# A change to a kernel

A Trainium2 kernel in raw Bass. Each change is traced through the code before it is run; then its result is given, and at the end why.

## The inputs

From the reference program:

~~~python
kernel_name = 'mk_seq_postln_d1_jaxref_r8_92af12'
~~~

The reference program's inputs, by name, type and shape:

~~~text
L0_attn_x: float32 [8, 1024, 128]
L0_attn_gamma: float32 [128]
L0_attn_beta: float32 [128]
L0_attn_f_in_w: float32 [512, 128]
L0_attn_f_conv_w: float32 [256, 1, 4]
L0_attn_f_conv_b: float32 [256]
L0_attn_f_xproj_w: float32 [40, 256]
L0_attn_f_dt_w: float32 [256, 8]
L0_attn_f_dt_b: float32 [256]
L0_attn_f_A_log: float32 [256, 16]
L0_attn_f_D: float32 [256]
L0_attn_f_out_w: float32 [128, 256]
L0_attn_b_in_w: float32 [512, 128]
L0_attn_b_conv_w: float32 [256, 1, 4]
L0_attn_b_conv_b: float32 [256]
L0_attn_b_xproj_w: float32 [40, 256]
L0_attn_b_dt_w: float32 [256, 8]
L0_attn_b_dt_b: float32 [256]
L0_attn_b_A_log: float32 [256, 16]
L0_attn_b_D: float32 [256]
L0_attn_b_out_w: float32 [128, 256]
L0_ffn_Wg: float32 [128, 8]
L0_ffn_bg: float32 [8]
L0_ffn_W0: float32 [8, 128, 512]
L0_ffn_b0: float32 [8, 512]
L0_ffn_W1: float32 [8, 128, 512]
L0_ffn_b1: float32 [8, 512]
L0_ffn_W2: float32 [8, 512, 128]
L0_ffn_b2: float32 [8, 128]
~~~

## The kernel

This version passes the check below.

~~~python
from contextlib import ExitStack
import concourse.bass as bass
import numpy as np
from concourse import mybir
F32 = mybir.dt.float32
BF16 = mybir.dt.bfloat16
ALU = mybir.AluOpType
ACT = mybir.ActivationFunctionType
AX_X = mybir.AxisListType.X
EXP_LN_TABLES = "natural_log_exp_and_others"
B, L, D = 8, 1024, 128
P = 128
DI = 2 * D
NH = DI // P
N = 16
TAPS = 4
R = 8
CH = 512
NC = L // CH
BLK = L // P
CB = CH // P
NSEG = 2 * NC
STEPS = NSEG * N
E = 8
HID = 512
HB = HID // P
UNITS = NC * E
SUBS = UNITS * HB
EPS = 1e-5
NEG = -3.0e38
BC = 2 * N
XR = 3 * BC + R
DIRS = ("f_", "b_")
PREPARE = {0: ("u", 0), 1: ("u", 1), 2: ("conv", 0), 8: ("xdbl", 0), 9: ("rest", 0),
           10: ("dt", 0), 11: ("dt", 1), 12: ("low", 0), 13: ("dtu", 0)}
Z_SLOTS = {6: 1, 23: 2, 38: 3, 53: 0}
FINISH = {1: ("gate", 0), 2: ("turn", 0), 3: ("turn", 1), 4: ("out", 0), 5: ("residual", 0)}
NEXT_NORM = {17: ("stats", 0), 18: ("spread", 0), 20: ("normal", 0), 29: ("xnT", 0), 30: ("xnT", 1),
             45: ("xnT", 2), 46: ("xnT", 3)}
ROUTE = {6: ("stats", 1), 7: ("spread", 1), 8: ("normal", 1), 9: ("x1T", 0), 10: ("logits", 0), 11: ("best", 0),
         12: ("comb", 0), 13: ("combT", 0), 14: ("b2", 0)}
SECOND = ("x1T", "combT", "b2")
OUT_NORM = {61: ("stats", 2), 62: ("spread", 2), 63: ("normal", 2)}
FFN_FROM = 11
def slot_events(k):
    def at(step):
        return step // STEPS, step % STEPS
    seg, local = divmod(k, N)
    u, r = divmod(k - FFN_FROM, 3)
    events = [("replicate", *at(k + 2)), ("decay", *at(k + 2))]
    hidden = [("hidden", -1, u * HB + j) for j in ((), (0, 1), (2, 3))[r] if 0 <= u < UNITS]
    events += hidden
    events += [("drive", *at(k + 1)), ("scan", 0, k), ("sum", *at(k - 2))]
    if r == 0 and 0 <= u < UNITS:
        events.append(("early", -1, u))
    tiles = []
    if local in FINISH:
        name, i = FINISH[local]
        tiles.append((name, (seg - 1) // NSEG, (seg - 1) % NSEG, i))
    if local in PREPARE:
        name, i = PREPARE[local]
        tiles.append((name, (seg + 1) // NSEG, (seg + 1) % NSEG, i))
        if name == "dt" and i == 0:
            tiles.append(("mid", (seg + 1) // NSEG, (seg + 1) % NSEG, 0))
    for table, off in ((NEXT_NORM, 1), (ROUTE, -1), (OUT_NORM, -1)):
        if k in table:
            tiles.append((table[k][0], off, 0, table[k][1]))
    events += tiles
    for du, j in ((), ((-1, 2), (-1, 3)), ((0, 0), (0, 1)))[r]:
        if 0 <= u + du < UNITS:
            events.append(("down", -1, (u + du) * HB + j))
    events += [("product",) + e[1:] for e in hidden]
    if r == 1 and 0 <= u - 1 < UNITS:
        events.append(("add", -1, u - 1))
    later = [(e[0], e[1], e[2], 1) for e in tiles if e[0] in SECOND]
    if r == 0 and 0 <= u < UNITS:
        events.append(("gates", -1, u))
    if k in Z_SLOTS:
        s = Z_SLOTS[k]
        later += [("z", 0 if s else 1, s, 0), ("z", 0 if s else 1, s, 1)]
    return events + later
ITERATION = [e for k in range(STEPS) for e in slot_events(k)]
SCRATCH_TILES = ("u", "z", "xdbl", "dt", "turn", "out", "xnT", "x1T", "logits", "combT", "b2")
LINKS = {"conv": TAPS - 1, "spread": 2, "normal": 4, "stats": 0, "best": 12, "comb": 5}
def events_of(b):
    return [e for e in ITERATION if not isinstance(b, int) or 0 <= b + e[1] < B]
def before(b, count):
    if isinstance(b, int):
        return sum(count(i) for i in range(-1, b))
    return before(1, count) + (b - 1) * count(1)
def tiles_of(b):
    return [e for e in events_of(b) if e[0] in SCRATCH_TILES]
def norms_of(b):
    return [e for e in events_of(b) if e[0] == "spread"]
def iterations(eng, do, loaded):
    do(-1)
    do(0)
    eng.wait_ge(*loaded)
    with eng.Fori(1, B - 1) as b:
        do(b)
    do(B - 1)
    do(B)
FFN = [("g", HB * e[2] + j) if e[0] == "gates" else ("h", e[2]) for e in ITERATION
       if e[0] in ("gates", "hidden") for j in range(HB if e[0] == "gates" else 1)]
FFN_AT = {t: i for i, t in enumerate(FFN)}
assert len(FFN) == 2 * SUBS
def build(nc, a, out):
    x_rows = a["x"].rearrange("b (c p) d -> b p c d", p=P)
    out_rows = out.rearrange("b (c p) d -> b p c d", p=P)
    with ExitStack() as ctx:
        def sb(name, shape, dt=F32):
            return ctx.enter_context(nc.sbuf_tensor(name, shape, dt))
        def psum(name, shape, dt=F32):
            return ctx.enter_context(nc.psum_tensor(name, shape, dt))
        def sem(name):
            return ctx.enter_context(nc.semaphore(name))
        ident = sb("ident", [P, P])
        flip = sb("flip", [P, P])
        pick = sb("pick", [3 * BC, BC, P], BF16)
        prio = sb("prio", [P, E])
        in_w = sb("in_w", [P, 2, 2 * DI])
        conv_w = sb("conv_w", [P, 2, NH, TAPS])
        conv_b = sb("conv_b", [P, 2, NH])
        xproj = sb("xproj", [P, 2, NH, XR])
        dt_w = sb("dt_w", [XR, 2, DI])
        dt_b = sb("dt_b", [P, 2, NH])
        a_log = sb("a_log", [P, 2, NH, N])
        a_exp = sb("a_exp", [P, 2, NH, N])
        a_neg = sb("a_neg", [P, 2, NH, N])
        d_skip = sb("d_skip", [P, 2, NH])
        out_w = sb("out_w", [P, 2, NH, D])
        gamma = sb("gamma", [P, 1])
        beta = sb("beta", [P, 1])
        wg = sb("wg", [P, E])
        bg = sb("bg", [P, E])
        w0 = sb("w0", [P, E, HID])
        w1 = sb("w1", [P, E, HID])
        w2 = sb("w2", [P, E, HB, D])
        b0 = sb("b0", [P, E, HB])
        b1 = sb("b1", [P, E, HB])
        b2 = sb("b2", [E, D])
        xn = sb("xn", [P, BLK, D])
        res = sb("res", [P, BLK, D])
        stats = sb("stats", [P, BLK, 6])
        mean = sb("mean", [P, BLK])
        apart = sb("apart", [P, BLK])
        rstd = sb("rstd", [P, BLK])
        var = sb("var", [P, BLK])
        newton = sb("newton", [P, BLK])
        xnT = sb("xnT", [P, 2, L])
        u_pad = sb("u_pad", [P, NH, TAPS - 1 + L])
        uc = sb("uc", [P, NH, CH])
        gate = sb("gate", [P, 2, CB, DI])
        parts = sb("parts", [3 * BC, 2, CH], BF16)
        rest = sb("rest", [P, CH])
        dt_low = rest
        mid = sb("mid", [3 * BC, CH], BF16)
        dt = sb("dt", [P, 2, NH, CH])
        dtu = sb("dtu", [P, 2, NH, CH])
        du = sb("du", [P, NH, CH])
        decay = sb("decay", [P, 4, NH, CH])
        c_rep = sb("c_rep", [P, 4, CH])
        drive = sb("drive", [P, 2, NH, CH])
        state = sb("state", [P, 4, NH, CH])
        last = sb("last", [P, N, NH])
        one = sb("one", [P, NH])
        y_turn = du
        x1 = sb("x1", [P, BLK, D])
        x1T = sb("x1T", [P, L])
        logits = sb("logits", [P, BLK, E])
        work = sb("work", [P, BLK, E])
        first = sb("first", [P, BLK, E])
        second = sb("second", [P, BLK, E])
        comb = sb("comb", [P, BLK, E])
        m1 = sb("m1", [P, BLK])
        m2 = sb("m2", [P, BLK])
        vmax = sb("vmax", [P, BLK])
        gap = sb("gap", [P, BLK])
        ratio = sb("ratio", [P, BLK])
        wsum = sb("wsum", [P, BLK])
        weight1 = sb("weight1", [P, BLK])
        weight2 = sb("weight2", [P, BLK])
        combT = uc[0:E].rearrange("e h t -> e (h t)")
        g_act = sb("g_act", [P, 2, HB, CH])
        hg = sb("hg", [P, 2, CH])
        b_rep = psum("b_rep", [P, 2, CH])
        scratch = psum("scratch", [P, CH])
        y_acc = psum("y_acc", [P, CB, DI])
        ffn_in = psum("ffn_in", [P, 2, CH])
        ffn_out = psum("ffn_out", [P, CB, D])
        mamba_loaded, ffn_loaded = sem("mamba_loaded"), sem("ffn_loaded")
        x_loaded, res_loaded, rows_ready, stored = (sem(n) for n in ("x_loaded", "res_loaded", "rows_ready", "stored"))
        a_ready, one_ready, pad_ready = sem("a_ready"), sem("one_ready"), sem("pad_ready")
        stats_ready, var_ready, log_ready, root_ready = sem("stats_ready"), sem("var_ready"), sem("log_ready"), sem("root_ready")
        scratch_ready, scratch_free, chain = sem("scratch_ready"), sem("scratch_free"), sem("chain")
        xn_ready, conv_ready, uc_ready = sem("xn_ready"), sem("conv_ready"), sem("uc_ready")
        hi_ready, rest_ready, mid_ready, parts_ready = sem("hi_ready"), sem("rest_ready"), sem("mid_ready"), sem("parts_ready")
        exp_ready, soft_ready, dt_ready = sem("exp_ready"), sem("soft_ready"), sem("dt_ready")
        dtu_ready, du_ready = sem("dtu_ready"), sem("du_ready")
        b_ready, c_ready, c_copied = sem("b_ready"), sem("c_ready"), sem("c_copied")
        decay_ready, drive_ready, scan_ready = sem("decay_ready"), sem("drive_ready"), sem("scan_ready")
        summed_rows = sem("summed_rows")
        last_ready, ch_ready, summed, gated = sem("last_ready"), sem("ch_ready"), sem("summed"), sem("gated")
        x1_ready, gap_ready, ratio_ready, comb_ready = (
            sem(n) for n in ("x1_ready", "gap_ready", "ratio_ready", "comb_ready"))
        tile_ready, g_ready, hg_ready, hg_used, unit_added = (
            sem(n) for n in ("tile_ready", "g_ready", "hg_ready", "hg_used", "unit_added"))
        def wait(eng, s, value):
            if not (isinstance(value, int) and value <= 0):
                eng.wait_ge(s, value)
        def tile_count(b, tile):
            return before(b, lambda i: len(tiles_of(i))) + tiles_of(b).index(tile) + 1
        def tile_wait(eng, b, tile):
            wait(eng, scratch_ready, tile_count(b, tile))
        def left_wait(eng, b, tile):
            wait(eng, scratch_free, tile_count(b, tile))
        def last_count(b, k):
            s, n = divmod(k, N)
            d, c = divmod(s, NC)
            return b * 2 * (NC - 1) * N + (d * (NC - 1) + c) * N + n + 1
        mamba_loads = [
            (ident[:], a["ident"]), (flip[:], a["flip"]), (pick[:], a["pick"]), (prio[:], a["prio"]),
            (gamma[:], a["gamma"].rearrange("(p o) -> p o", o=1)), (beta[:], a["beta"].rearrange("(p o) -> p o", o=1)),
        ]
        for i, d in enumerate(DIRS):
            mamba_loads += [
                (in_w[:, i, :], a[d + "in_w"]),
                (conv_w[:, i], a[d + "conv_w"].rearrange("(h p) t -> p h t", p=P)),
                (conv_b[:, i], a[d + "conv_b"]),
                (dt_w[3 * BC:XR, i, :], a[d + "dt_w"]),
                (dt_b[:, i], a[d + "dt_b"]),
                (a_log[:, i], a[d + "A_log"].rearrange("(h p) n -> p h n", p=P)),
                (d_skip[:, i], a[d + "D"]),
                (out_w[:, i], a[d + "out_w"].rearrange("(h p) d -> p h d", p=P)),
                (xproj[:, i, :, 3 * BC:XR], a[d + "xproj_w"][:, 0:R].rearrange("(h p) r -> p h r", p=P)),
            ]
            for c in range(3):
                mamba_loads.append((xproj[:, i, :, c * BC:(c + 1) * BC],
                                    a[d + "xproj_w"][:, R:R + BC].rearrange("(h p) r -> p h r", p=P)))
        ffn_loads = [
            (wg[:], a["Wg"]), (bg[:], a["bg"].rearrange("(o e) -> o e", o=1).to_broadcast([P, E])),
            (w0[:], a["W0"].rearrange("e d h -> d e h")), (w1[:], a["W1"].rearrange("e d h -> d e h")),
            (w2[:], a["W2"].rearrange("e (j p) d -> p e j d", p=P)),
            (b0[:], a["b0"]), (b1[:], a["b1"]),
            (b2[:], a["b2"]),
        ]
        block = ctx.enter_context(nc.Block())
        @block.sync
        def _(sp):
            sp.sem_inc(stored, 16)
            sp.dma_start(xn[:], x_rows[0]).then_inc(x_loaded, 16)
            for dst, src in mamba_loads:
                sp.dma_start(dst, src).then_inc(mamba_loaded, 16)
            sp.dma_start(res[:], x_rows[0]).then_inc(res_loaded, 16)
            for dst, src in ffn_loads:
                sp.dma_start(dst, src).then_inc(ffn_loaded, 16)
            for b in range(-1, B + 1):
                if 0 < b < B:
                    sp.wait_ge(x1_ready, b)
                    sp.dma_start(res[:], x_rows[b]).then_inc(res_loaded, 16)
                if b + 2 < B:
                    tile_wait(sp, b, ("xnT", 1, 0, 2 * NC - 1))
                    sp.dma_start(xn[:], x_rows[b + 2]).then_inc(x_loaded, 16)
                if b > 0:
                    sp.wait_ge(rows_ready, b)
                    sp.dma_start(out_rows[b - 1], x1[:]).then_inc(stored, 16)
            sp.wait_ge(stored, 16 * (B + 1))
        @block.tensor
        def _(pe):
            claimed = []
            def claim(b, c_step=None):
                if not claimed or claimed[-1][0] == "C":
                    ahead = c_step if c_step is not None else 0 if b < 0 else B * STEPS
                    wait(pe, c_copied, claimed[-1][1] if claimed else ahead)
                if not claimed or claimed[-1][0] != "C":
                    mine = len([t for t in claimed if t[0] != "C"])
                    wait(pe, scratch_free, before(b, lambda i: len(tiles_of(i))) + mine)
                claimed.append(("tile",) if c_step is None else ("C", c_step + 1))
            def replicate(b, q, k):
                s, n = divmod(k, N)
                if n == 0:
                    wait(pe, parts_ready, q * NSEG + s + 1)
                wait(pe, drive_ready, q * STEPS + k - 1)
                pe.matmul(b_rep[:, k % 2, :], pick[:, n, :], parts[:, s % 2, :],
                          start=True, stop=True).then_inc(b_ready, 1)
                claim(b, q * STEPS + k)
                pe.matmul(scratch[:], pick[:, N + n, :], parts[:, s % 2, :],
                          start=True, stop=True).then_inc(c_ready, 1)
            def sum_states(b, q, k):
                s, n = divmod(k, N)
                if n == 0:
                    wait(pe, gated, q * NSEG + s)
                    wait(pe, du_ready, q * NSEG + s + 1)
                    for i in range(CB):
                        for h in range(NH):
                            pe.matmul(y_acc[:, i, h * P:(h + 1) * P], du[:, h, i * P:(i + 1) * P], ident[:],
                                      start=(i % 2 == 0 and h == 0), stop=False, is_transpose=True,
                                      skip_group_check=True)
                wait(pe, ch_ready, q * STEPS + k + 1)
                for i in range(CB):
                    for h in range(NH):
                        mm = pe.matmul(y_acc[:, i, h * P:(h + 1) * P], state[:, k % 4, h, i * P:(i + 1) * P],
                                       ident[:], start=False, stop=(n == N - 1), is_transpose=True,
                                       skip_group_check=True)
                mm.then_inc(summed, 1)
            def scratch_tile(b, q, name, s, i):
                d, c = divmod(s, NC)
                if name == "xnT":
                    if i == 0:
                        wait(pe, xn_ready, q + 1)
                    claim(b)
                    d, g = divmod(i, NC)
                    for j in range(CB):
                        r = g * CB + j
                        mm = pe.transpose(scratch[:, j * P:(j + 1) * P], xn[:, (BLK - 1 - r) if d else r, :],
                                          (flip if d else ident)[:])
                elif name == "u":
                    claim(b)
                    mm = pe.matmul(scratch[:], in_w[:, d, i * P:(i + 1) * P], xnT[:, d, c * CH:(c + 1) * CH],
                                   start=True, stop=True)
                elif name == "z":
                    claim(b)
                    for j in range(2):
                        t0 = c * CH + (2 * i + j) * P
                        mm = pe.matmul(scratch[:, j * DI:(j + 1) * DI], xnT[:, d, t0:t0 + P],
                                       in_w[:, d, DI:2 * DI], start=True, stop=True)
                elif name == "xdbl":
                    wait(pe, uc_ready, q * NSEG + s + 1)
                    claim(b)
                    for h in range(NH):
                        mm = pe.matmul(scratch[0:XR, :], xproj[:, d, h, :], uc[:, h, :], start=(h == 0),
                                       stop=(h == NH - 1))
                elif name == "dt":
                    if i == 0:
                        wait(pe, hi_ready, q * NSEG + s + 1)
                    claim(b)
                    mm = pe.matmul(scratch[:], dt_w[3 * BC:XR, d, i * P:(i + 1) * P], dt_low[3 * BC:XR, :],
                                   start=True, stop=True)
                elif name == "turn":
                    if i == 0:
                        wait(pe, gated, q * NSEG + s + 1)
                    claim(b)
                    for j in range(CB):
                        at = CB - 1 - j if d else j
                        mm = pe.transpose(scratch[:, at * P:(at + 1) * P],
                                          gate[:, s % 2, j, i * P:(i + 1) * P], (flip if d else ident)[:])
                elif name == "out":
                    claim(b)
                    for j in range(CB):
                        for h in range(NH):
                            mm = pe.matmul(scratch[:, j * D:(j + 1) * D], y_turn[:, h, j * P:(j + 1) * P],
                                           out_w[:, d, h, :], start=(h == 0), stop=(h == NH - 1))
                elif name == "x1T":
                    if i == 0:
                        wait(pe, x1_ready, q + 1)
                    claim(b)
                    for j in range(CB):
                        mm = pe.transpose(scratch[:, j * P:(j + 1) * P], x1[:, i * CB + j, :], ident[:])
                elif name == "logits":
                    claim(b)
                    for j in range(BLK):
                        mm = pe.matmul(scratch[:, j * E:(j + 1) * E], x1T[:, j * P:(j + 1) * P], wg[:],
                                       start=True, stop=True)
                elif name == "combT":
                    if i == 0:
                        wait(pe, comb_ready, q + 1)
                    claim(b)
                    for j in range(CB):
                        mm = pe.matmul(scratch[0:E, j * P:(j + 1) * P], comb[:, i * CB + j, :], ident[:],
                                       start=True, stop=True)
                elif name == "b2":
                    claim(b)
                    for j in range(CB):
                        r = i * CB + j
                        mm = pe.matmul(scratch[:, j * D:(j + 1) * D], combT[:, r * P:(r + 1) * P], b2[:],
                                       start=True, stop=True)
                mm.then_inc(scratch_ready, 1)
            def ffn_tile(q, kind, sub):
                at = FFN_AT[(kind, sub)]
                if at >= 2:
                    old = FFN[at - 2]
                    wait(pe, g_ready if old[0] == "g" else hg_ready, q * SUBS + old[1] + 1)
                u, j = divmod(sub, HB)
                c, e = divmod(u, E)
                pe.matmul(ffn_in[:, at % 2, :], (w1 if kind == "g" else w0)[:, e, j * P:(j + 1) * P],
                          x1T[:, c * CH:(c + 1) * CH], start=True, stop=True).then_inc(tile_ready, 1)
            def down(q, sub):
                u, j = divmod(sub, HB)
                wait(pe, hg_ready, q * SUBS + sub + 1)
                if j == 0 and u:
                    wait(pe, unit_added, q * UNITS + u)
                for i in range(CB):
                    mm = pe.matmul(ffn_out[:, i, :], hg[:, sub % 2, i * P:(i + 1) * P], w2[:, u % E, j, :],
                                   start=(j == 0 and i == 0), stop=(j == HB - 1), skip_group_check=True)
                mm.then_inc(hg_used, 1)
            def iteration(b):
                claimed.clear()
                for name, off, *arg in events_of(b):
                    if name == "replicate":
                        replicate(b, b + off, *arg)
                    elif name == "sum":
                        sum_states(b, b + off, *arg)
                    elif name in SCRATCH_TILES:
                        scratch_tile(b, b + off, name, *arg)
                    elif name in ("early", "gates"):
                        for j in range(HB // 2) if name == "early" else range(HB // 2, HB):
                            ffn_tile(b + off, "g", arg[0] * HB + j)
                    elif name == "hidden":
                        ffn_tile(b + off, "h", *arg)
                    elif name == "down":
                        down(b + off, *arg)
            pe.wait_ge(mamba_loaded, 16 * len(mamba_loads))
            iterations(pe, iteration, (ffn_loaded, 16 * len(ffn_loads)))
        @block.scalar
        def _(act):
            def exp_ln_tables():
                act.preload_act_table_set(EXP_LN_TABLES)
            def copy_c(q, k):
                wait(act, ch_ready, q * STEPS + k - 3)
                wait(act, c_ready, q * STEPS + k + 1)
                act.activation(c_rep[:, k % 4, :], scratch[:], ACT.Copy).then_inc(c_copied, 1)
            def decays(q, k):
                s, n = divmod(k, N)
                if n == 0:
                    wait(act, dt_ready, q * NSEG + s + 1)
                wait(act, scan_ready, q * STEPS + k - 3)
                for h in range(NH):
                    e = act.activation(decay[:, k % 4, h, :], dt[:, s % 2, h, :], ACT.Exp,
                                       scale=a_neg[:, s // NC, h, n:n + 1])
                e.then_inc(decay_ready, 1)
            def root(b, event):
                nth = before(b, lambda i: len(norms_of(i))) + norms_of(b).index(event)
                wait(act, var_ready, nth + 1)
                act.activation(rstd[:], var[:], ACT.Ln).then_inc(log_ready, 1)
                wait(act, log_ready, nth + 1)
                act.activation(rstd[:], rstd[:], ACT.Exp, scale=-0.5).then_inc(root_ready, 1)
            def gates(q, u):
                if u >= 2:
                    wait(act, hg_ready, q * SUBS + (u - 1) * HB)
                for j in range(HB):
                    at = FFN_AT[("g", u * HB + j)]
                    wait(act, tile_ready, q * 2 * SUBS + at + 1)
                    act.activation(g_act[:, u % 2, j, :], ffn_in[:, at % 2, :], ACT.Silu,
                                   bias=b1[:, u % E, j:j + 1]).then_inc(g_ready, 1)
                if FFN_FROM + 3 * u not in Z_SLOTS:
                    exp_ln_tables()
            def scratch_tile(b, q, event):
                name, off, s, i = event
                d, c = divmod(s, NC)
                if name != "b2":
                    tile_wait(act, b, event)
                if name == "xnT":
                    act.activation(xnT[:, i // NC, (i % NC) * CH:(i % NC + 1) * CH], scratch[:], ACT.Identity,
                                   bias=beta[:], scale=gamma[:]).then_inc(scratch_free, 1)
                elif name == "u":
                    wait(act, conv_ready, q * NSEG + s)
                    t0 = TAPS - 1 + c * CH
                    act.activation(u_pad[:, i, t0:t0 + CH], scratch[:], ACT.Copy).then_inc(scratch_free, 1)
                elif name == "z":
                    act.activation(gate[:, s % 2, 2 * i:2 * i + 2, :],
                                   scratch[:].rearrange("p (i e) -> p i e", i=2), ACT.Silu).then_inc(scratch_free, 1)
                    if i == 1:
                        wait(act, conv_ready, q * NSEG + s + 1)
                        act.activation(uc[:], uc[:], ACT.Silu).then_inc(uc_ready, 1)
                        exp_ln_tables()
                elif name == "xdbl":
                    wait(act, summed_rows, q * NSEG + s - 1)
                    act.activation(rest[0:XR, :], scratch[0:XR, :], ACT.Copy).then_inc(scratch_free, 1)
                    left_wait(act, b, event)
                    act.activation(parts[:, s % 2, :], rest[0:3 * BC, :], ACT.Copy).then_inc(hi_ready, 1)
                elif name == "dt":
                    wait(act, drive_ready, q * STEPS + N * (s - 1))
                    act.activation(dtu[:, s % 2, i, :], scratch[:], ACT.Identity, bias=dt_b[:, d, i:i + 1])
                    act.activation(dt[:, s % 2, i, :], scratch[:], ACT.Abs,
                                   bias=dt_b[:, d, i:i + 1]).then_inc(scratch_free, 1)
                    if i == NH - 1:
                        left_wait(act, b, event)
                        act.activation(dt[:, s % 2], dt[:, s % 2], ACT.Exp, scale=-1.0).then_inc(exp_ready, 1)
                        wait(act, exp_ready, q * NSEG + s + 1)
                        act.activation(dt[:, s % 2], dt[:, s % 2], ACT.Ln, bias=1.0).then_inc(soft_ready, 1)
                elif name == "turn":
                    act.activation(y_turn[:, i, :], scratch[:], ACT.Copy).then_inc(scratch_free, 1)
                elif name == "out":
                    act.activation(rest[:], scratch[:], ACT.Copy).then_inc(scratch_free, 1)
                elif name == "x1T":
                    act.activation(x1T[:, i * CH:(i + 1) * CH], scratch[:], ACT.Copy).then_inc(scratch_free, 1)
                elif name == "logits":
                    act.activation(logits[:], scratch[:, 0:BLK * E].rearrange("p (i e) -> p i e", i=BLK),
                                   ACT.Copy).then_inc(scratch_free, 1)
                elif name == "combT":
                    if not isinstance(b, int) or b < B:
                        wait(act, dtu_ready, b * NSEG + 2)
                    act.activation(combT[:, i * CH:(i + 1) * CH], scratch[0:E, :], ACT.Copy).then_inc(scratch_free, 1)
            def iteration(b):
                for event in events_of(b):
                    name, off, *arg = event
                    if name == "replicate":
                        copy_c(b + off, *arg)
                    elif name == "decay":
                        decays(b + off, *arg)
                    elif name == "spread":
                        root(b, event)
                    elif name == "mid":
                        s = arg[0]
                        wait(act, rest_ready, (b + off) * NSEG + s + 1)
                        act.activation(parts[BC:2 * BC, s % 2, :], rest[BC:2 * BC, :], ACT.Copy)
                        act.activation(mid[2 * BC:, :], rest[2 * BC:3 * BC, :], ACT.Copy).then_inc(mid_ready, 1)
                    elif name == "comb":
                        wait(act, gap_ready, b + off + 1)
                        act.activation(ratio[:], gap[:], ACT.Exp).then_inc(ratio_ready, 1)
                    elif name == "gates":
                        gates(b + off, *arg)
                    elif name in SCRATCH_TILES:
                        scratch_tile(b, b + off, event)
            act.wait_ge(mamba_loaded, 16 * len(mamba_loads))
            exp_ln_tables()
            act.activation(a_exp[:], a_log[:], ACT.Exp).then_inc(a_ready, 1)
            act.wait_ge(a_ready, 1)
            act.activation(a_neg[:], a_exp[:], ACT.Copy, scale=-1.0).then_inc(a_ready, 1)
            act.wait_ge(a_ready, 2)
            iterations(act, iteration, (ffn_loaded, 16 * len(ffn_loads)))
        @block.gpsimd
        def _(pool):
            pool.memset(one[:], 1.0).then_inc(one_ready, 1)
            pool.wait_ge(one_ready, 1)
            with pool.Fori(0, B) as b:
                for k in range(STEPS):
                    s, n = divmod(k, N)
                    pool.wait_ge(scan_ready, b * STEPS + k + 1)
                    pool.wait_ge(c_copied, b * STEPS + k + 1)
                    if s % NC < NC - 1:
                        pool.tensor_tensor(last[:, n, :], state[:, k % 4, :, CH - 1], one[:],
                                           ALU.mult).then_inc(last_ready, 1)
                        pool.wait_ge(last_ready, last_count(b, k))
                    pool.tensor_tensor(state[:, k % 4], state[:, k % 4],
                                       c_rep[:, k % 4:k % 4 + 1, :].to_broadcast([P, NH, CH]),
                                       ALU.mult).then_inc(ch_ready, 1)
        @block.vector
        def _(dve):
            linked = [0]
            def links(b):
                return sum(LINKS.get(e[0], 0) for e in events_of(b))
            def link(b, ins):
                linked[0] += 1
                ins.then_inc(chain, 1)
                dve.wait_ge(chain, before(b, links) + linked[0])
            def spread_over(v):
                return v[:].rearrange("p (i o) -> p i o", o=1).to_broadcast([P, BLK, E])
            def stats_of(b, q, which):
                if which == 0:
                    wait(dve, x_loaded, 16 * (q + 1))
                elif which == 1:
                    wait(dve, summed_rows, (q + 1) * NSEG)
                else:
                    wait(dve, unit_added, (q + 1) * UNITS)
                for i in range(BLK):
                    ins = dve.bn_stats(stats[:, i, :], (xn, res, x1)[which][:, i, :])
                ins.then_inc(stats_ready, 1)
            def spread(b, event):
                nth = before(b, lambda i: len(norms_of(i))) + norms_of(b).index(event)
                wait(dve, stats_ready, nth + 1)
                dve.tensor_tensor(mean[:], stats[:, :, 1], stats[:, :, 4], ALU.add)
                dve.tensor_tensor(apart[:], stats[:, :, 1], stats[:, :, 4], ALU.subtract)
                link(b, dve.tensor_tensor(var[:], stats[:, :, 2], stats[:, :, 5], ALU.add))
                dve.tensor_scalar(mean[:], mean[:], 0.5, None, ALU.mult)
                dve.tensor_scalar(var[:], var[:], 1.0 / D, EPS, ALU.mult, ALU.add)
                link(b, dve.scalar_tensor_tensor(apart[:], apart[:], 0.25, apart[:], ALU.mult, ALU.mult))
                dve.tensor_tensor(var[:], var[:], apart[:], ALU.add).then_inc(var_ready, 1)
            def normal(b, q, which, nth):
                wait(dve, root_ready, nth + 1)
                link(b, dve.tensor_tensor(newton[:], var[:], rstd[:], ALU.mult))
                link(b, dve.tensor_tensor(newton[:], newton[:], rstd[:], ALU.mult))
                link(b, dve.tensor_scalar(newton[:], newton[:], -0.5, 1.5, ALU.mult, ALU.add))
                link(b, dve.tensor_tensor(rstd[:], rstd[:], newton[:], ALU.mult))
                src, dst, done = ((xn, xn, xn_ready), (res, x1, x1_ready), (x1, x1, rows_ready))[which]
                if which == 1:
                    wait(dve, stored, 16 * (q + 1))
                for i in range(BLK):
                    ins = dve.tensor_scalar(dst[:, i, :], src[:, i, :], mean[:, i:i + 1], rstd[:, i:i + 1],
                                            ALU.subtract, ALU.mult)
                ins.then_inc(done, 1)
            def drive_step(q, k):
                s, n = divmod(k, N)
                if n == 0:
                    wait(dve, dtu_ready, q * NSEG + s + 1)
                wait(dve, b_ready, q * STEPS + k + 1)
                wait(dve, scan_ready, q * STEPS + k - 1)
                dve.tensor_tensor(drive[:, k % 2], dtu[:, s % 2],
                                  b_rep[:, k % 2:k % 2 + 1, :].to_broadcast([P, NH, CH]),
                                  ALU.mult).then_inc(drive_ready, 1)
            def scan_step(q, k):
                s, n = divmod(k, N)
                wait(dve, drive_ready, q * STEPS + k + 1)
                wait(dve, decay_ready, q * STEPS + k + 1)
                wait(dve, summed, q * STEPS + k - 3)
                if s % NC:
                    wait(dve, last_ready, last_count(q, k - N))
                for h in range(NH):
                    ins = dve.tensor_tensor_scan(state[:, k % 4, h, :], decay[:, k % 4, h, :], drive[:, k % 2, h, :],
                                                 last[:, n, h:h + 1] if s % NC else 0.0, ALU.mult, ALU.add)
                ins.then_inc(scan_ready, 1)
            def convolve(b, q, s):
                d, c = divmod(s, NC)
                left_wait(dve, b, ("u", 1 if s == 0 else 0, s, 1))
                for t in reversed(range(TAPS)):
                    for h in range(NH):
                        taps = u_pad[:, h, c * CH + t:c * CH + t + CH]
                        w = conv_w[:, d, h, t:t + 1]
                        if t == TAPS - 1:
                            ins = dve.tensor_scalar(uc[:, h, :], taps, w, conv_b[:, d, h:h + 1], ALU.mult, ALU.add)
                        else:
                            ins = dve.scalar_tensor_tensor(uc[:, h, :], taps, w, uc[:, h, :], ALU.mult, ALU.add)
                    if t:
                        link(b, ins)
                ins.then_inc(conv_ready, 1)
            def times_u(q, s):
                wait(dve, soft_ready, q * NSEG + s + 1)
                dve.scalar_tensor_tensor(dt[:, s % 2], dtu[:, s % 2], 0.0, dt[:, s % 2], ALU.max,
                                         ALU.add).then_inc(dt_ready, 1)
                wait(dve, uc_ready, q * NSEG + s + 1)
                wait(dve, summed, q * STEPS + N * (s - 1) + 1)
                for h in range(NH):
                    ins = dve.tensor_scalar(du[:, h, :], uc[:, h, :], d_skip[:, s // NC, h:h + 1], None, ALU.mult)
                ins.then_inc(du_ready, 1)
                wait(dve, dt_ready, q * NSEG + s + 1)
                dve.tensor_tensor(dtu[:, s % 2], dt[:, s % 2], uc[:], ALU.mult).then_inc(dtu_ready, 1)
            def hidden(q, sub):
                u, j = divmod(sub, HB)
                at = FFN_AT[("h", sub)]
                wait(dve, tile_ready, q * 2 * SUBS + at + 1)
                wait(dve, g_ready, q * SUBS + sub + 1)
                if sub >= 2:
                    wait(dve, hg_used, q * SUBS + sub - 1)
                dve.scalar_tensor_tensor(hg[:, sub % 2, :], ffn_in[:, at % 2, :], b0[:, u % E, j:j + 1],
                                         g_act[:, u % 2, j, :], ALU.add, ALU.mult).then_inc(hg_ready, 1)
            def add_unit(b, q, u):
                c, e = divmod(u, E)
                wait(dve, hg_used, q * SUBS + HB * (u + 1))
                if u:
                    wait(dve, unit_added, q * UNITS + u)
                else:
                    left_wait(dve, b, ("b2", -1, 0, 1))
                for i in range(CB):
                    r = c * CB + i
                    ins = dve.scalar_tensor_tensor(x1[:, r, :], ffn_out[:, i, :], comb[:, r, e:e + 1], x1[:, r, :],
                                                   ALU.mult, ALU.add)
                ins.then_inc(unit_added, 1)
            def first_best(b, of, best, mask):
                link(b, dve.tensor_reduce(best[:], of[:], AX_X, ALU.max))
                link(b, dve.tensor_tensor(mask[:], of[:], spread_over(best), ALU.is_equal))
                link(b, dve.tensor_tensor(mask[:], mask[:], prio[:].rearrange("p (o e) -> p o e", o=1)
                                          .to_broadcast([P, BLK, E]), ALU.mult))
                link(b, dve.tensor_reduce(vmax[:], mask[:], AX_X, ALU.max))
                link(b, dve.tensor_tensor(mask[:], mask[:], spread_over(vmax), ALU.is_equal))
            def best_two(b):
                left_wait(dve, b, ("logits", -1, 0, 0))
                link(b, dve.tensor_tensor(logits[:], logits[:], bg[:].rearrange("p (o e) -> p o e", o=1)
                                          .to_broadcast([P, BLK, E]), ALU.add))
                first_best(b, logits, m1, first)
                link(b, dve.scalar_tensor_tensor(work[:], first[:], NEG, logits[:], ALU.mult, ALU.add))
                first_best(b, work, m2, second)
                dve.tensor_tensor(gap[:], m2[:], m1[:], ALU.subtract).then_inc(gap_ready, 1)
            def shares(b, q):
                dve.wait_ge(ratio_ready, q + 1)
                link(b, dve.tensor_scalar(wsum[:], ratio[:], 1.0, None, ALU.add))
                link(b, dve.reciprocal(weight1[:], wsum[:]))
                link(b, dve.tensor_tensor(weight2[:], weight1[:], ratio[:], ALU.mult))
                link(b, dve.tensor_tensor(first[:], first[:], spread_over(weight1), ALU.mult))
                link(b, dve.tensor_tensor(second[:], second[:], spread_over(weight2), ALU.mult))
                dve.tensor_tensor(comb[:], first[:], second[:], ALU.add).then_inc(comb_ready, 1)
            def scratch_rows(i):
                return scratch[:].rearrange("p (i e) -> p i e", i=i)
            def iteration(b):
                linked[0] = 0
                for event in events_of(b):
                    name, off, *arg = event
                    q = b + off
                    if name == "drive":
                        drive_step(q, *arg)
                    elif name == "scan":
                        scan_step(q, *arg)
                    elif name == "stats":
                        stats_of(b, q, arg[1])
                    elif name == "spread":
                        spread(b, event)
                    elif name == "normal":
                        nth = before(b, lambda i: len(norms_of(i))) + norms_of(b).index(("spread", off, *arg))
                        normal(b, q, arg[1], nth)
                    elif name == "conv":
                        convolve(b, q, arg[0])
                    elif name == "rest":
                        s = arg[0]
                        wait(dve, hi_ready, q * NSEG + s + 1)
                        dve.tensor_tensor(rest[0:3 * BC, :], rest[0:3 * BC, :], parts[:, s % 2, :],
                                          ALU.subtract).then_inc(rest_ready, 1)
                    elif name == "low":
                        s = arg[0]
                        wait(dve, mid_ready, q * NSEG + s + 1)
                        dve.tensor_tensor(parts[2 * BC:, s % 2, :], rest[2 * BC:3 * BC, :], mid[2 * BC:, :],
                                          ALU.subtract).then_inc(parts_ready, 1)
                    elif name == "dtu":
                        times_u(q, arg[0])
                    elif name == "gate":
                        s = arg[0]
                        wait(dve, summed, q * STEPS + N * (s + 1))
                        for g in range(2):
                            ins = dve.tensor_tensor(gate[:, s % 2, 2 * g:2 * g + 2, :], y_acc[:, 2 * g:2 * g + 2, :],
                                                    gate[:, s % 2, 2 * g:2 * g + 2, :], ALU.mult)
                        ins.then_inc(gated, 1)
                    elif name == "residual":
                        d, c = divmod(arg[0], NC)
                        at = CB * (NC - 1 - c if d else c)
                        wait(dve, res_loaded, 16 * (q + 1))
                        if d:
                            wait(dve, summed_rows, q * NSEG + arg[0])
                        left_wait(dve, b, ("out", off, *arg))
                        dve.scalar_tensor_tensor(res[:, at:at + CB, :], res[:, at:at + CB, :], 1.0 if d else 2.0,
                                                 rest[:].rearrange("p (i e) -> p i e", i=CB), ALU.mult,
                                                 ALU.add).then_inc(summed_rows, 1)
                    elif name == "best":
                        best_two(b)
                    elif name == "comb":
                        shares(b, q)
                    elif name == "b2":
                        tile_wait(dve, b, event)
                        rows = x1[:, arg[1] * CB:(arg[1] + 1) * CB, :]
                        dve.tensor_tensor(rows, scratch_rows(CB), rows, ALU.add).then_inc(scratch_free, 1)
                    elif name == "product":
                        hidden(q, *arg)
                    elif name == "add":
                        add_unit(b, q, *arg)
                assert not isinstance(b, int) or linked[0] == links(b), (linked, links(b))
            dve.memset(u_pad[:, :, 0:TAPS - 1], 0.0).then_inc(pad_ready, 1)
            dve.wait_ge(pad_ready, 1)
            dve.wait_ge(mamba_loaded, 16 * len(mamba_loads))
            iterations(dve, iteration, (ffn_loaded, 16 * len(ffn_loads)))
def kernel(**inputs):
    import numpy as _np
    import concourse.bacc as _bacc
    from concourse import mybir as _mybir
    from concourse.bass_utils import run_bass_kernel_spmd as _run
    def flat(v):
        return _np.ascontiguousarray(v)
    laid = {"x": flat(inputs["L0_attn_x"]), "gamma": flat(inputs["L0_attn_gamma"]), "beta": flat(inputs["L0_attn_beta"])}
    for d in ("f_", "b_"):
        pre = "L0_attn_" + d
        for name in ("in_w", "xproj_w", "dt_w", "out_w"):
            laid[d + name] = flat(_np.asarray(inputs[pre + name]).T)
        laid[d + "conv_w"] = flat(_np.asarray(inputs[pre + "conv_w"])[:, 0, :])
        laid[d + "A_log"] = flat(inputs[pre + "A_log"])
        for name in ("conv_b", "dt_b", "D"):
            laid[d + name] = flat(_np.asarray(inputs[pre + name]).reshape(NH, P).T)
    for name in ("Wg", "bg", "W0", "W1", "W2", "b2"):
        laid[name] = flat(inputs["L0_ffn_" + name])
    for name in ("b0", "b1"):
        laid[name] = flat(_np.asarray(inputs["L0_ffn_" + name]).reshape(E, HB, P).transpose(2, 0, 1))
    laid["ident"] = _np.eye(P, dtype=_np.float32)
    laid["flip"] = flat(_np.eye(P, dtype=_np.float32)[::-1])
    rows = _np.arange(3 * BC)[:, None, None] % BC == _np.arange(BC)[None, :, None]
    import ml_dtypes as _ml
    laid["pick"] = flat(_np.broadcast_to(rows, (3 * BC, BC, P)).astype(_ml.bfloat16))
    laid["prio"] = flat(_np.broadcast_to(_np.arange(E, 0, -1, dtype=_np.float32), (P, E)))
    nc = _bacc.Bacc("TRN2", target_bir_lowering=False, num_devices=1)
    arrays, args = {}, {}
    for name, v in laid.items():
        arrays[f"in_{name}"] = v
        args[name] = nc.dram_tensor(f"in_{name}", v.shape, _mybir.dt.from_np(v.dtype), kind="ExternalInput").ap()
    out = nc.dram_tensor("out_0", (B, L, D), F32, kind="ExternalOutput").ap()
    build(nc, args, out)
    r = _run(nc, [arrays], core_ids=[0])
    return r.results[0]["out_0"]
~~~

## The check

Each version is built for the chip and then run in the instruction-level simulator with its race detector on. The run must end, and the outputs must be finite and agree with the reference within bounds. A version can fail by a data race, a semaphore race, a deadlock, NaN or inf, wrong values, a read of memory that it has not written, or a refusal by the build. The simulator fills memory that was never written with NaN and refuses most reads of bytes that still belong to an earlier tile.

## Change 1, to the kernel above

~~~diff
--- before.py
+++ after.py
@@ -66,11 +66,11 @@
         if k in table:
             tiles.append((table[k][0], off, 0, table[k][1]))
     events += tiles
-    for du, j in ((), ((-1, 2), (-1, 3)), ((0, 0), (0, 1)))[r]:
+    for du, j in (((-1, 2), (-1, 3)), (), ((0, 0), (0, 1)))[r]:
         if 0 <= u + du < UNITS:
             events.append(("down", -1, (u + du) * HB + j))
     events += [("product",) + e[1:] for e in hidden]
-    if r == 1 and 0 <= u - 1 < UNITS:
+    if r == 0 and 0 <= u - 1 < UNITS:
         events.append(("add", -1, u - 1))
     later = [(e[0], e[1], e[2], 1) for e in tiles if e[0] in SECOND]
     if r == 0 and 0 <= u < UNITS:
~~~

### Trace

1. The diff.
   - Hunk line 1: the `down` table indexed by r. Subs 2 and 3 of unit u-1 move from the r=1 slot to the r=0 slot. This touches PSUM `ffn_out`, SBUF `hg`, and semaphores `hg_ready`, `hg_used`.
   - Hunk line 2: `add` of unit u-1 moves from r=1 to r=0. This touches `x1`, `comb`, `ffn_out`, `unit_added`, `hg_used` and the `scratch_free` wait of unit 0.

2. The slots follow `u, r = divmod(k - FFN_FROM, 3)`. k=11 gives u=0, r=0, where u-1=-1 adds nothing. k=12 and 13 carry hidden subs 0,1 and 2,3, with downs 0,1 in k=13. k=14 gives u=1, r=0 and now carries downs 2,3 and `("add", -1, 0)`. A middle unit, u=8, has k=35 and adds unit 7. The last, u-1=15, has k=59; its add was at k=60. 59 is below 64, so no unit drops out.

3. Can the moved downs run at k=14? `down` waits `hg_ready` for sub+1, so 3 and 4 within q. Those come from DVE products at k=13. Product 2 needs `hg_used` 1 and product 3 needs 2, given by PE downs 0 and 1 at k=13, which are issued before PE reaches k=14. The early tile g4 waits on FFN index at-2, which is h2, also a k=13 product. These waits all point backward, so the PE side closes. The order of subs in `hg` and `ffn_out` is still 0,1,2,3, and the wait at `if j == 0 and u` still precedes the next unit's first down.

4. Can the add get its matmuls? `wait(dve, hg_used, q * SUBS + HB * (u + 1))` needs 4 for unit 0. PE gives it in k=14 after replicate, sum, early and the `b2` i=0 tile. PE's replicate needs drives up to k=14, produced in DVE slot 13. That wait closes too.

5. Unit 0 has one more wait: `left_wait(dve, b, ("b2", -1, 0, 1))`. Who frees that tile, and when? `ROUTE` has `14: ("b2", 0)`, and `SECOND` contains "b2", so its second half comes from `later = [(e[0], e[1], e[2], 1) ...]`, returned as `events + later`. In slot 14 the order is: b2 i=0, down 2, down 3, add 0, then gates and b2 i=1 in the `later` list, the latter first.

6. The release of b2 i=1 is in the DVE branch: `dve.tensor_tensor(rows, scratch_rows(CB), rows, ALU.add).then_inc(scratch_free, 1)`. ACT's `scratch_tile` has no branch that increments for b2. So DVE waits in add 0 for an increment that DVE itself issues only after add 0. Originally add 0 was at k=15, behind that instruction.

7. Could another increment meet the value? Scratch tiles counted inside an iteration: u0 (k=0), u1 (1), turn 0 (2), turn 1 (3), out (4), z twice (6), xdbl (8), x1T twice (9), dt 0 and logits (10), dt 1 (11), combT twice (13), b2 0 (14), b2 1 (14). That makes b2 i=1 the 17th, so the wait is base+17. DVE stands there with base+16 released. PE may go on to write b2 i=1, since its claim needs only base+16, and to issue gate tiles. At k=15 its replicate of step 17 calls `claim` with the previous entry a tile, which waits `scratch_free` at base+17. No further tile can be written or copied by ACT, so the 17th release can come from nowhere else.

8. Does it occur on every schedule, and where first? `events_of(-1)` keeps only offsets with 0 <= -1+off, and `events_of(0)` drops every offset -1 event. The add therefore first appears at b=1, first trip of `eng.Fori(1, B - 1)`. There PE stops at k=15, Pool and ACT run out of scan and c tiles, and SP never sees `rows_ready`. The queue of an engine is in order, as the Trainium skill's page "PSUM — Partial Sum Buffer" says of VectorE's strict FIFO, and this `wait_ge` blocks everything behind it.

9. Is there an earlier fault? Iterations -1 and 0 contain no moved event, and slots 0 to 13 of b=1 are unchanged. At k=14, downs 2 and 3 write `ffn_out`, which DVE has not yet begun reading, so no collision arises. The `assert` on `linked` counts only `LINKS` names, and neither moved event is one; `FFN_AT` depends only on gates and hidden. The build gives no complaint.

10. For the later adds (u>=1) the waits are `hg_used` and `unit_added`, and both point backward; only unit 0 is circular. The single finding is certain: DVE at b=1, k=14 waits for its own later b2 release. The forecast is a hang.

Verdict before the run: it deadlocks (chance of passing: 2 in 100).

### Result

The version deadlocked.

~~~text
DeadlockException: Deadlock detected!
simulate(): machine quiescent with 15 timeline(s) still parked — deadlock:
  Core 0: PE waits for ACT, ACT waits for PE.
  The program has branches, so an instruction said to be still to come may never run.
  Core 0: PE is stuck at I-1644 (Matmult, kernel.py:287): scratch_free (Sem114) is 68 and mu
~~~

## Trying a fix

Step 6 found it; step 7 gives the count. Iterations -1 and 0 hold 11 + 41 = 52 scratch tiles, and 16 releases in b=1 make `scratch_free` 68. The message is cut before its target, likely 69: PE lacks the `b2` release queued behind DVE's add.

~~~diff
--- before.py
+++ after.py
@@ -71,7 +71,7 @@
             events.append(("down", -1, (u + du) * HB + j))
     events += [("product",) + e[1:] for e in hidden]
+    later = [(e[0], e[1], e[2], 1) for e in tiles if e[0] in SECOND]
     if r == 0 and 0 <= u - 1 < UNITS:
-        events.append(("add", -1, u - 1))
-    later = [(e[0], e[1], e[2], 1) for e in tiles if e[0] in SECOND]
+        later.append(("add", -1, u - 1))
     if r == 0 and 0 <= u < UNITS:
         events.append(("gates", -1, u))
~~~

In slot 14 DVE now handles the second `b2` before add 0, so its release precedes the wait for it. PE needs only the first `b2` release for that tile. Downs and adds stay at r == 0, and tile counts and `LINKS` are unchanged. Later adds wait on downs of the same slot, which need only earlier products. The remaining risk is a race that the hang hid in the moved downs; none appears in the waits. Chance of passing: 93 in 100.

The patched version passed the check.

The pass confirms that placing add 0 behind the second `b2` half ends the hang, and that no second fault stood behind it in the simulator; the patched version was not run on a chip. The patch cures the fault. The moved downs (subs 2 and 3) and the adds stay in the r == 0 slots, and on DVE the order differs from the change in slot 14 alone, so nothing of the change is given up. Both moved lines ran together.

## Why change 1 failed

The rule comes from the code: a wait on an in-order queue cannot be met when the only increment that completes its count stands later on that same queue. Before the change, add 0 was at r == 1, in slot 15, so everything slot 14 returned through `events + later` was already behind DVE.

A chip would hang likewise (not run): the Trainium skill's PSUM page states that the VectorE queue is strict FIFO.

The trace in hindsight. The forecast was right, and by the real cause. Steps 5 to 7 decided it: the unit 0 wait, DVE as sole releaser of b2 i=1, and the count base+17 against base+16. Step 5 has one false detail: "gates and b2 i=1 in the `later` list, the latter first". `gates` is appended to `events`, so it comes before b2 i=1, and in slot 14 `later` holds b2 i=1 alone. The verdict is untouched, since both follow the add. The patched version changes only where the add is appended, and its pass supports this reading.

To carry over. When an event moves to an earlier slot in a schedule shared by several engines, expand that slot in list order and check that each count the event waits for is incremented before it on the same queue, or can be completed by another queue that does not depend on it; include increments from events appended in a later list.
